# A change to a kernel

A Trainium2 kernel in Tile. Each change is traced through the code before it is run; then its result is given, and at the end why.

## The kernel

This version passes the check below. Parts that the changes do not touch are left out, as marked.

~~~python
import math
from contextlib import ExitStack
import concourse.bass as bass
import concourse.tile as tile
from concourse import mybir
from concourse.bass import ds, ts
from concourse.masks import make_identity
from concourse._compat import with_exitstack
F32 = mybir.dt.float32
I32 = mybir.dt.int32
F32R = mybir.dt.float32r
F8 = mybir.dt.float8e4
AF = mybir.ActivationFunctionType
ALU = mybir.AluOpType
P = 128
EPS = 1e-5
TINY = 2.0**-126
@with_exitstack
def retention_ffn_sandwich(
    ctx: ExitStack,
    tc: tile.TileContext,
    x: bass.AP,
# ... lines 23 to 37 left out
):
    nc = tc.nc
    NT, D = x.shape
    I = gate_w.shape[1]
    NC = D // P
    NI = I // P
    TB = 512
    NS = TB // P
    NB = NT // TB
    Q = 32
    NQ = P // Q
    const = ctx.enter_context(tc.tile_pool(name="const", bufs=1))
    wpool = ctx.enter_context(tc.tile_pool(name="weights", bufs=1))
    xpool = ctx.enter_context(tc.tile_pool(name="x", bufs=2 * NS))
    big = ctx.enter_context(tc.tile_pool(name="big", bufs=1))
    work = ctx.enter_context(tc.tile_pool(name="work", bufs=2))
    small = ctx.enter_context(tc.tile_pool(name="small", bufs=3))
    dram = ctx.enter_context(tc.tile_pool(name="dram", bufs=2 * NS, space=bass.MemoryType.DRAM))
    ps_a = ctx.enter_context(tc.tile_pool(name="ps_a", bufs=1, space=bass.MemoryType.PSUM))
    ps_f = ctx.enter_context(tc.tile_pool(name="ps_f", bufs=2, space=bass.MemoryType.PSUM))
    ps_d = ctx.enter_context(tc.tile_pool(name="ps_d", bufs=1, space=bass.MemoryType.PSUM))
    class InOrder:
        def __init__(self, engine):
            self.engine = engine
        def __getattr__(self, name):
            op = getattr(self.engine, name)
            return lambda *args, **kwargs: tc.keep_in_program_order(op(*args, **kwargs))
    pe, dve, act, pool, sp = (
        InOrder(e) for e in (nc.tensor, nc.vector, nc.scalar, nc.gpsimd, nc.sync)
    )
    def load_x(t, s, queues):
        xt = xpool.tile([P, D], F32, tag="x", name=f"x_{t}_{s}")
        w = D // len(queues)
        for h, queue in enumerate(queues):
            queue.dma_start(xt[:, ts(h, w)], x[ds(t * TB + s * P, P), ts(h, w)])
        return xt
    x_first = [load_x(0, s, [sp, act]) for s in range(NS)]
    def load_const(src, cols, name):
        t = const.tile([P, cols], F32, tag=name, name=name)
        act.dma_start(t, src)
        return t
    def load_square(src, name):
        w = wpool.tile([P, NC, D], F32, tag=name, name=name)
        v = src.rearrange("(c p) f -> p c f", p=P)
        for h in range(2):
            sp.dma_start(w[:, 2 * h : 2 * h + 2, :], v[:, 2 * h : 2 * h + 2, :])
        return w
    beta_sb = load_const(beta, NC, "beta_sb")
    wv_sb = load_square(wvT, "wv_sb")
    wq_sb = load_square(wqT, "wq_sb")
    gamma_sb = load_const(gamma, NC, "gamma_sb")
    lnb_sb = load_const(lnb, NC, "lnb_sb")
# ... lines 90 to 92 left out
    gate_sb = wpool.tile([P, NC, I], F32R, tag="gate_sb", name="gate_sb")
    up_sb = wpool.tile([P, NC, I], F32R, tag="up_sb", name="up_sb")
    down_sb = wpool.tile([P, NI, D], F32R, tag="down_sb", name="down_sb")
# ... lines 96 to 98 left out
    PW = 2 * NC * P
# ... lines 100 to 106 left out
    ident = const.tile([P, P], F32, tag="ident", name="ident")
    make_identity(nc, ident)
    mean_r = const.tile([P, P], F32R, tag="mean_r", name="mean_r")
    mean_w = mean_r.bitcast(F32)
    dve.memset(mean_w, 1.0 / D)
    eps_sb = const.tile([P, 1], F32, tag="eps_sb", name="eps_sb")
    dve.memset(eps_sb, EPS)
    neg_low = const.tile([P, 1], F32, tag="neg_low", name="neg_low")
    dve.memset(neg_low, -(2.0**-6))
    low_unit = const.tile([P, 1], F32, tag="low_unit", name="low_unit")
    dve.memset(low_unit, 1.5 * 2.0**14)
    neg_max = const.tile([P, 1], F32, tag="neg_max", name="neg_max")
    dve.memset(neg_max, -448.0)
    nhalf = const.tile([P, NS], F32, tag="nhalf", name="nhalf")
    dve.memset(nhalf, -0.5)
    carry = const.tile([P, NC], F32, tag="carry", name="carry")
    NF = 2 * NI
    over = const.tile([P, NF], F32, tag="over", name="over")
    total = const.tile([P, 1], F32, tag="total", name="total")
    lam = const.tile([P, NC], F32, tag="lam", name="lam")
    act.activation(lam[:, 0:1], eps_sb, AF.Exp)
    def decay():
        act.activation(lam, beta_sb, AF.Exp, scale=-math.log(2.0))
        dve.tensor_scalar(lam, lam, -1.0, 1.0, ALU.mult, ALU.add)
        dve.tensor_scalar(lam, lam, TINY, 1.0, ALU.max, ALU.min)
    def scratch(n):
        t = big.tile([P, 4, PW], F32, tag="x1n", name=f"scr_{n}", bufs=2)
        return [t[:, j, :] for j in range(4)]
    s0, s1 = scratch(0), scratch(1)
    s2 = work.tile([P, PW], F32, tag="xn", name="scr_2", bufs=1)
    NFIRST = 8
# ... lines 138 to 140 left out
    freed_by = [
        max((m for m in range(n) if places[n][0] in places[m]), default=None)
        for n in range(len(pieces))
    ]
    def as_dst(z, n):
        return z.rearrange("p (a b) -> p a b", a=pieces[n][0].shape[1])
    def load_piece(n):
        sp.dma_start(as_dst(parts[places[n][0]], n), pieces[n][1])
    def round_weights():
        def unit(n):
            w, c = (parts[k] for k in places[n])
            dve.tensor_scalar(c.bitcast(I32), w.bitcast(I32), 0x7F800000, None, ALU.bitwise_and)
            open_units.append((n, c))
        def finish(n):
            w, c = (parts[k] for k in places[n])
            if any(m == n for m, _ in open_units):
                units()
            dve.tensor_tensor(w, w, c, ALU.add)
            yield
            dve.tensor_tensor(pieces[n][0], as_dst(w, n), as_dst(c, n), ALU.subtract)
            for m in range(n + 1, len(pieces)):
                if freed_by[m] == n:
                    load_piece(m)
            yield
        unit(0)
        yield
        for n in range(len(pieces)):
            if n + 1 < len(pieces):
                unit(n + 1)
                yield
            yield from finish(n)
    open_units = []
    rounding = round_weights()
    def units():
        while open_units:
            _, c = open_units.pop(0)
            act.activation(c, c, AF.Relu, bias=neg_low)
            act.activation(c, c, AF.Identity, scale=1.5 * 2.0**20, bias=low_unit)
    def rounds(n, now=True):
        for _ in range(n):
            next(rounding, None)
            if now:
                units()
    def find_over():
        k = 0
        for j in range(4):
            for w in (gate_sb, up_sb, down_sb):
                v = w[:, ts(j, NI // 4), :] if w is down_sb else w[:, :, ts(j, I // 4)]
                for sign in (1.0, -1.0):
                    tag = "ret" if k >= 6 else "xn"
                    seen = work.tile(list(v.shape), F8, tag=tag, name=f"seen_{k}", bufs=2 if k >= 6 else 1)
                    act.activation(
                        seen, v.bitcast(F32), AF.Relu, bias=neg_max, scale=sign,
                        accum_out=over[:, k : k + 1], saturate=False,
                    )
                    k += 1
                    yield
    search = find_over()
    def pass_over():
        dve.reduce_sum(total, over, mybir.AxisListType.X)
        po = ps_tile("over_all")
        pe.matmul(po[:, :1], mean_w, total, start=True, stop=True)
        dve.tensor_scalar(total, po[:, :1], 3e38, 3e38, ALU.mult, ALU.mult)
        dve.tensor_scalar(total, total, 0.0, None, ALU.mult)
        dve.tensor_scalar(ds_sb, ds_sb, total, None, ALU.add)
    def stats(src, mv):
        st = small.tile([P, 6], F32, tag="st", name="st")
        dve.bn_stats(st, src)
        dve.bn_aggr(mv, st)
    def rstd_in_place(var, n):
        pool.tensor_scalar(var, var, EPS, 1.0, ALU.add, ALU.mult)
        pool.tensor_tensor(var, var, nhalf[:, :n], ALU.pow)
    def moments(src):
        mv = small.tile([P, 2], F32, tag="mv", name="mv")
        stats(src, mv)
        rstd_in_place(mv[:, 1:2], 1)
        return mv
    def center_scale(dst, src, mv):
        dve.tensor_scalar(dst, src, mv[:, 0:1], mv[:, 1:2], ALU.subtract, ALU.mult)
    def shift_scale(dst, src, mv):
        nb = small.tile([P, 1], F32, tag="nb", name="nb", bufs=1)
        act.activation(nb, mv[:, 0:1], AF.Identity, scale=-1.0)
        act.activation(nb, nb, AF.Identity, scale=mv[:, 1:2])
        act.activation(dst, src, AF.Identity, bias=nb, scale=mv[:, 1:2])
    def project(po, w, col, parts, tokens=slice(None)):
        out = po.rearrange("p (g j) -> p g j", j=Q) if len(parts[0].shape) == 4 else po
        for c in range(NC):
            for h, part in enumerate(parts):
                pe.matmul(
                    out[:, tokens], w[:, c, ts(col, P)], part[:, c, tokens],
                    start=(c == 0 and h == 0), stop=(c == NC - 1 and h == len(parts) - 1),
                )
    homes = {"pa0": ps_a, "pa1": ps_a, "pf": ps_f, "pd0": ps_d, "pd1": ps_d, "pd2": ps_d, "pd3": ps_d}
    pa_turn = [1]
    def ps_tile(name, home="pa"):
        if home == "pa":
            pa_turn[0] = 1 - pa_turn[0]
            home = f"pa{pa_turn[0]}"
        elif home[:2] == "pa":
            pa_turn[0] = int(home[2])
        return homes[home].tile([P, TB], F32, tag=home, name=name)
    def turn(src, name, home="pa"):
        pt = ps_tile(name, home).rearrange("p (c j) -> p c j", c=NC)
        for c in range(NC):
            pe.transpose(pt[:, c, :], src[:, ts(c, P)], ident)
        return pt
    def turn_by_blocks(dst, src, tag, name):
        t = work.tile([P, NQ, NC, Q], F32, tag=tag, name=name)
        dve.transpose(t, src.rearrange("p (c a i) -> p a c i", c=NC, a=NQ))
        m = dram.tile([P, NQ, NC, Q], F32, tag="turn", name=f"m{name}", bufs=2)
        for b in range(NQ):
            sp.dma_start(
                m[:, b].rearrange("(a i) c j -> i a (c j)", a=NQ),
                t[ts(b, Q)].rearrange("i a c j -> i a (c j)"),
            )
        sp.dma_start(dst, m)
    FAST = 3
    H = TB // 2
    order = [("v", j) for j in (1, 6, 2, 7, 4, 5, 3)]
    order += [("q", j) for j in (1, 6, 2, 7, 4, 5, 3)]
    order += [("g", j) for j in (1, 2, 6, 7, 4, 5, 3)]
    banks = {"v": {1: 0, 6: 1, 5: 0}, "q": {1: 1, 6: 0, 5: 1}, "g": {1: 0, 6: 0, 5: 1}}
    squares = {"v": (wvT, wv_sb), "q": (wqT, wq_sb), "g": (wgT, lambda: wg_sb)}
    operands = {}
    def weight_sums():
        for k, (src, w) in squares.items():
            w = w() if callable(w) else w
            v = src.rearrange("(c p) f -> p c f", p=P)
            a11, a12, a21, a22 = (w[:, i : i + 2, o : o + H] for o in (0, H) for i in (0, 2))
            operands[k] = {1: v[:, 0:2, 0:H], 2: v[:, 2:4, 0:H], 4: v[:, 2:4, H:D]}
            done = {}
            for j, x, y, op in (
                (5, a21, a22, ALU.add), (6, 5, a11, ALU.subtract),
                (7, a11, a21, ALU.subtract), (3, a12, 6, ALU.subtract),
            ):
                t = work.tile([P, D], F32, tag="tok", name=f"sum_{k}{j}", bufs=4)
                done[j] = t.rearrange("p (c f) -> p c f", c=2)
                x, y = (done[o] if isinstance(o, int) else o for o in (x, y))
                dve.tensor_tensor(done[j], x, y, op)
                operands[k][j] = dram.tile([P, 2, H], F32, tag=f"sum_{k}{j}", name=f"dsum_{k}{j}", bufs=1)
                sp.dma_start(operands[k][j], done[j])
                yield
    sums = weight_sums()
    RING = 4
    total_products = len(order) * (NB - FAST)
    fetched = [0]
    def fetch_weights():
        n = fetched[0]
        if n < total_products:
            k, j = order[n % len(order)]
            sp.dma_start(w_ring[:, n % RING], operands[k][j])
            fetched[0] += 1
    class Retention:
        def __init__(self, t, xt=None):
            self.t = t
            self.xt = xt or [load_x(t, s, [sp]) for s in range(NS)]
            self.mv = small.tile([P, NS, 2], F32, tag="mv4", name=f"mv4_{t}", bufs=2)
            self.pv, self.pq, self.pg, self.ret, self.g = {}, {}, {}, {}, {}
            self.po, self.mvo, self.x1n, self.ptx, self.kept = {}, {}, {}, {}, {}
            self.center = shift_scale if t < 2 else center_scale
            self.fast = t >= FAST
            self.made = 0
        def stats(self, s):
            stats(self.xt[s], self.mv[:, s, :])
        def rstd(self, s=None):
            if s is None:
                rstd_in_place(self.mv[:, :, 1], NS)
            else:
                rstd_in_place(self.mv[:, s, 1:2], 1)
        def new_xnT(self):
            self.xnT = big.tile([P, TB // Q, NC, Q], F32, tag="xnT", name=f"xnT_{self.t}")
            self.by_chunk = self.xnT.rearrange("p g c j -> p c g j")
        def shift(self):
            mean, rstd = self.mv[:, :, 0], self.mv[:, :, 1]
            pool.tensor_scalar(mean, mean, -1.0, 1.0, ALU.mult, ALU.mult)
            pool.tensor_tensor(mean, mean, rstd, ALU.mult)
        def norm_x(self, s, shifted=False):
            if self.t < 3:
                xn = work.tile([P, D], F32, tag="tok", name=f"xn_{self.t}_{s}", bufs=4)
            else:
                self.pair = work.tile([P, 2, D], F32, tag="xn", name=f"xn_{self.t}_{s}", bufs=1)
                xn = self.pair[:, 0, :]
            if shifted:
                mean, rstd = self.mv[:, s, 0:1], self.mv[:, s, 1:2]
                act.activation(xn, self.xt[s], AF.Identity, bias=mean, scale=rstd)
            else:
                center_scale(xn, self.xt[s], self.mv[:, s, :])
            self.x1n[s] = xn
        def turn_x(self, s, home="pa"):
            self.ptx[s] = turn(self.x1n.pop(s), f"ptx_{self.t}_{s}", home)
        def keep_x(self, s, copy=act.copy):
            copy(self.by_chunk[:, :, ts(s, NQ)], self.ptx.pop(s).rearrange("p c (b j) -> p c b j", j=Q))
        def send_x(self, s):
            if s == 0:
                self.m = dram.tile([TB, D], F32, tag="turn_x", name=f"mx_{self.t}", bufs=2)
            if self.t < 3:
                sq = work.tile([P, D], F32, tag="ret", name=f"xs_{self.t}_{s}")
            else:
                sq = self.pair[:, 1, :]
            dve.transpose(
                sq.rearrange("p (a c j) -> p a c j", a=NQ, c=NC),
                self.x1n.pop(s).rearrange("p (c a i) -> p a c i", c=NC, a=NQ),
            )
            sp.dma_start(self.m[ts(s, P), :], sq)
        def fetch_x(self):
            for a in range(NQ):
                sp.dma_start(
                    self.xnT[ts(a, Q)].rearrange("p g c j -> p g (c j)"),
                    self.m[:, ts(a, P)].rearrange("(g i) f -> i g f", i=Q),
                )
        def input_sums(self, *which):
            x = self.by_chunk
            b11, b12, b21, b22 = (
                x[:, i : i + 2, g : g + TB // Q // 2, :] for i in (0, 2) for g in (0, TB // Q // 2)
            )
            ts_ = [t_sums[:, k].rearrange("p c (g j) -> p c g j", j=Q) for k in range(4)]
            self.right = {1: b11, 2: b21, 3: b22, 5: ts_[0], 6: ts_[1], 7: ts_[2], 4: ts_[3]}
            ops = {1: (ts_[0], b12, b11), 2: (ts_[1], b22, ts_[0]), 3: (ts_[2], b22, b12), 4: (ts_[3], b21, ts_[1])}
            for k in which:
                dst, x, y = ops[k]
                pool.tensor_tensor(dst, x, y, ALU.subtract)
        def products(self, n=1):
            for _ in range(n):
                self.product()
        def product(self):
            k, j = order[self.made]
            n = (self.t - FAST) * len(order) + self.made
            self.made += 1
            w = w_ring[:, n % RING]
            if j in (1, 6, 5):
                bank = ps_tile(f"p{k}{j}_{self.t}", f"pa{banks[k][j]}").rearrange("p (c f) -> p c f", c=2)
                if j == 6:
                    self.bank_b = bank
                else:
                    self.bank_a = bank
            bank = self.bank_b if j in (6, 7, 4) else self.bank_a
            for o in range(2):
                out_ = bank[:, o]
                if len(self.right[j].shape) == 4:
                    out_ = out_.rearrange("p (g j) -> p g j", j=Q)
                for c in range(2):
                    pe.matmul(
                        out_, w[:, c, ts(o, P)], self.right[j][:, c],
                        start=(j in (1, 6, 5) and o == 0 and c == 0), stop=True,
                        skip_group_check=True,
                    )
            fetch_weights()
            c12, p1, s167 = (mids[:, m] for m in (1, 2, 3))
            if j == 1:
                act.copy(p1, bank)
            elif j == 6:
                dve.tensor_tensor(c12, bank, p1, ALU.add)
            elif j == 7:
                dve.tensor_tensor(s167, bank, p1, ALU.add)
            elif j == 2:
                self.take(k, 0, 0, bank)
            elif j == 4:
                dve.tensor_tensor(p1, bank, p1, ALU.add)
                self.take(k, 1, 0, p1)
            elif j == 5:
                dve.tensor_tensor(s167, bank, s167, ALU.add)
                self.take(k, 1, 1, s167)
            else:
                dve.tensor_tensor(c12, bank, c12, ALU.add)
                self.take(k, 0, 1, c12)
        def take(self, k, o, h, src):
            if k == "v":
                if o == h == 0:
                    self.y = big.tile([P, NC, TB], F32, tag="y", name=f"y_{self.t}")
                first = (self.t * TB) % seq == 0
                for c in (2 * o, 2 * o + 1):
# ... lines 412 to 415 left out
                    dve.tensor_tensor_scan(
                        self.y[:, c, ts(h, H)], lam[:, c : c + 1].to_broadcast([P, H]),
                        src[:, c - 2 * o], start, ALU.mult, ALU.add,
                    )
                if h:
                    dve.tensor_copy(carry[:, ts(o, 2)], self.y[:, ts(o, 2), TB - 1])
            elif k == "q":
                y = self.y[:, ts(o, 2), ts(h, H)]
                dve.tensor_tensor(y, src, y, ALU.mult)
                if o == h == 0:
                    self.sum = work.tile([P, TB], F32, tag="rstd", name=f"ysum_{self.t}", bufs=1)
                to = self.sum[:, ts(h, H)]
                if o == h:
                    pool.tensor_tensor(to, y[:, 0], y[:, 1], ALU.add)
                else:
                    pool.tensor_tensor(to, to, y[:, 0], ALU.add)
                    pool.tensor_tensor(to, to, y[:, 1], ALU.add)
            else:
                act.activation(mids[:, 2 * o + h], src, AF.Silu)
        def v(self, c, home="pa", tokens=slice(None)):
            if c not in self.pv:
                self.pv[c] = ps_tile(f"pv_{self.t}_{c}", home)
            project(self.pv[c], wv_sb, c, [self.by_chunk], tokens)
        def scan(self, c):
            home = big if self.t == 1 and c > 1 else work
            tag, bufs = ("fuse", 3) if home is big else ("ret", 2)
            self.ret[c] = ret = home.tile([P, TB], F32, tag=tag, name=f"ret_{self.t}_{c}", bufs=bufs)
            first = (self.t * TB) % seq == 0
            dve.tensor_tensor_scan(
                ret,
                lam[:, c : c + 1].to_broadcast([P, TB]),
                self.pv.pop(c),
                0.0 if first else carry[:, c : c + 1],
                ALU.mult,
                ALU.add,
            )
            dve.tensor_copy(carry[:, c : c + 1], ret[:, TB - 1 : TB])
        def q(self, c, home="pa", tokens=slice(None)):
            if c not in self.pq:
                self.pq[c] = ps_tile(f"pq_{self.t}_{c}", home)
            project(self.pq[c], wq_sb, c, [self.by_chunk], tokens)
        def y_of(self, c):
            if c == 0:
                self.y = big.tile([P, NC, TB], F32, tag="y", name=f"y_{self.t}")
                self.sum = work.tile([P, TB], F32, tag="rstd", name=f"ysum_{self.t}", bufs=1)
            y = self.y
            dve.tensor_tensor(y[:, c, :], self.pq.pop(c), self.ret.pop(c), ALU.mult)
            if c == 1:
                pool.tensor_tensor(self.sum, y[:, 0, :], y[:, 1, :], ALU.add)
            elif c > 1:
                pool.tensor_tensor(self.sum, self.sum, y[:, c, :], ALU.add)
        def halves(self):
            self.hi, self.lo = (
                work.tile([P, TB], F32R, tag="ret", name=f"half_{self.t}") for _ in range(2)
            )
            act.copy(self.hi, self.sum)
            dve.tensor_tensor(self.lo, self.sum, self.hi, ALU.subtract)
        def average(self, dst):
            if self.t == 0:
                pe.matmul(dst, mean_w, self.sum, start=True, stop=True)
            else:
                pe.matmul(dst, mean_r, self.hi, start=True, stop=False)
                pe.matmul(dst, mean_r, self.lo, start=False, stop=True)
        def mean(self):
            self.mu = ps_tile(f"mu_{self.t}", "pa1" if self.fast else "pa")
            self.average(self.mu)
        def center_y(self):
            y = self.y
            self.sum = work.tile([P, TB], F32, tag="rstd", name=f"sqsum_{self.t}", bufs=1)
            for c in range(NC):
                dve.tensor_tensor(y[:, c, :], y[:, c, :], self.mu, ALU.subtract)
                if c == 0:
                    act.activation(self.sum, y[:, 0, :], AF.Square)
                else:
                    sq = work.tile([P, TB], F32, tag="ret", name=f"sq_{self.t}_{c}")
                    act.activation(sq, y[:, c, :], AF.Square)
                    pool.tensor_tensor(self.sum, self.sum, sq, ALU.add)
        def var(self):
            var = ps_tile(f"var_{self.t}", "pa1" if self.fast else "pa")
            self.average(var)
            self.sum = work.tile([P, TB], F32, tag="rstd", name=f"rstd_{self.t}", bufs=1)
            act.activation(self.sum, var, AF.Sqrt, bias=eps_sb)
        def rstd_y(self):
            dve.reciprocal(self.sum, self.sum)
        def gate(self, c, home="pa"):
            self.pg[c] = ps_tile(f"pg_{self.t}_{c}", home)
            project(self.pg[c], wg_sb, c, [self.by_chunk])
        def silu(self, c):
            home = big if self.t == 0 and c == 3 else work
            tag = "fuse" if home is big else "sg"
            self.g[c] = home.tile([P, TB], F32, tag=tag, name=f"g_{self.t}_{c}", bufs=3)
            act.activation(self.g[c], self.pg.pop(c), AF.Silu)
        def g_of(self, c, home="pa"):
            self.gate(c, home)
            self.silu(c)
        def scale_y(self, c):
            y = self.y
            dve.scalar_tensor_tensor(
                y[:, c, :], y[:, c, :], gamma_sb[:, c : c + 1], self.sum, ALU.mult, ALU.mult
            )
        def gate_y(self, c):
            y = self.y[:, c, :]
            if self.fast:
                y = y.rearrange("p (h f) -> p h f", h=2)
                g = mids[:, 2 * (c // 2) : 2 * (c // 2) + 2, c % 2, :]
            else:
                g = self.g.pop(c)
            dve.scalar_tensor_tensor(y, y, lnb_sb[:, c : c + 1], g, ALU.add, ALU.mult)
        def z(self, c):
            self.scale_y(c)
            self.gate_y(c)
        def o(self, s, home="pa"):
            self.po[s] = ps_tile(f"po_{self.t}_{s}", home)
            for c in range(NC):
                pe.matmul(
                    self.po[s], self.y[:, c, ts(s, P)], wo_sb[:, c, :],
                    start=(c == 0), stop=(c == NC - 1),
                )
        def o_moments(self, s):
            self.mvo[s] = moments(self.po[s])
        def x1_of(self, s):
            self.x1n[s] = work.tile([P, D], F32, tag="tok", name=f"x1n_{self.t}_{s}", bufs=4)
            self.center(self.x1n[s], self.po.pop(s), self.mvo[s])
            pool.tensor_tensor(self.xt[s], self.xt[s], self.x1n[s], ALU.add)
            self.kept[s] = dram.tile([P, D], F32, tag="kept", name=f"kept_{self.t}_{s}")
            sp.dma_start(self.kept[s], self.xt[s])
        def x1_moments(self, s):
            self.mvo[s] = moments(self.xt[s])
        def x1n_of(self, s):
            self.center(self.x1n[s], self.xt[s], self.mvo.pop(s))
        def new_x1nT(self):
            self.x1nT = big.tile(
                [P, 2, NC, TB], F32R, tag="x1n", name=f"x1nT_{self.t}", bufs=2
            )
            self.pt = {}
        def turn_x1n(self, s, home="pa"):
            self.pt[s] = turn(self.x1n.pop(s), f"pt1_{self.t}_{s}", home)
        def move_x1n(self, s):
            x1n = self.x1n.pop(s)
            dst = x1n.rearrange("p (b c j) -> p b c j", b=NQ, c=NC)
            turn_by_blocks(dst, x1n, "ret", f"xs1_{self.t}_{s}")
            self.pt[s] = dst.rearrange("p b c j -> p c b j")
        def part(self, h, s):
            part = self.x1nT[:, h, :, ts(s, P)]
            if len(self.pt[s].shape) == 4:
                part = part.rearrange("p c (b j) -> p c b j", j=Q)
            return part
        def upper_of(self, s):
            act.copy(self.part(0, s), self.pt[s])
        def rest_of(self, s):
            dve.tensor_tensor(self.part(1, s), self.pt[s], self.part(0, s), ALU.subtract)
            self.pt.pop(s)
    class Ffn:
        def __init__(self, a):
            self.t, self.kept = a.t, a.kept
            self.parts = [a.x1nT[:, 0], a.x1nT[:, 1]]
            self.f, self.g = {}, {}
            self.last = self.t == NB - 1
            self.lag = 4 if self.last else 2
            if self.last:
                self.more = [
                    big.tile([P, 2, 2, TB], F32R, tag=tag, name=f"more_{tag}") for tag in ("xnT", "y")
                ]
        def gate(self, i):
            pg = ps_f.tile([P, TB], F32, tag="pf", name=f"pfg_{self.t}_{i}")
            project(pg, gate_sb, i, self.parts)
            self.g[i] = work.tile([P, TB], F32, tag="sg", name=f"gate_{self.t}_{i}", bufs=3)
            act.activation(self.g[i], pg, AF.Silu, scale=gs_sb[:, i : i + 1])
        def up(self, i):
            self.pu = ps_f.tile([P, TB], F32, tag="pf", name=f"pfu_{self.t}_{i}")
            project(self.pu, up_sb, i, self.parts)
        def fuse(self, i):
            g = self.g[i]
            dve.scalar_tensor_tensor(g, self.pu, us_sb[:, i : i + 1], g, ALU.mult, ALU.mult)
            k = i % 7
            if self.last and k > 2:
                f = self.more[(k - 3) // 2][:, (k - 3) % 2, :, :]
            else:
                f = big.tile([P, 2, TB], F32R, tag="fuse", name=f"fuse_{self.t}_{i}", bufs=3)
            act.copy(f[:, 0, :], g)
            self.f[i] = f
        def rest(self, i):
            f = self.f[i]
            dve.tensor_tensor(f[:, 1, :], self.g.pop(i), f[:, 0, :], ALU.subtract)
        def sums(self):
            self.pds = [ps_tile(f"pd_{self.t}_{s}", f"pd{s}") for s in range(NS)]
        def down(self, i, tokens=None):
            f = self.f[i]
            for s in range(NS) if tokens is None else tokens:
                for h in range(2):
                    pe.matmul(
                        self.pds[s], f[:, h, ts(s, P)], down_sb[:, i, :],
                        start=(i == 0 and h == 0), stop=(i == NI - 1 and h == 1),
                    )
        def fetch(self):
            self.x1 = []
            for s in range(NS):
                x1 = xpool.tile([P, D], F32, tag="x", name=f"x1_{self.t}_{s}")
                sp.dma_start(x1, self.kept[s])
                self.x1.append(x1)
            self.d = [None] * NS
            self.mv = small.tile([P, NS, 2], F32, tag="mv4", name=f"mvd_{self.t}", bufs=2)
        def scale(self, s):
            self.d[s] = work.tile([P, D], F32, tag="tok", name=f"d_{self.t}_{s}", bufs=4)
            dve.tensor_tensor(self.d[s], self.pds[s], ds_sb, ALU.mult)
        def stats(self, s):
            stats(self.d[s], self.mv[:, s, :])
        def rstd(self, s=None):
            if s is None:
                rstd_in_place(self.mv[:, :, 1], NS)
            else:
                rstd_in_place(self.mv[:, s, 1:2], 1)
        def shift(self):
            mean, rstd = self.mv[:, :, 0], self.mv[:, :, 1]
            pool.tensor_scalar(mean, mean, -1.0, 1.0, ALU.mult, ALU.mult)
            pool.tensor_tensor(mean, mean, rstd, ALU.mult)
        def norm_shifted(self, s):
            mean, rstd = self.mv[:, s, 0:1], self.mv[:, s, 1:2]
            act.activation(self.d[s], self.d[s], AF.Identity, bias=mean, scale=rstd)
        def rstd_by_root(self, s):
            var = self.mv[:, s, 1:2]
            act.activation(var, var, AF.Sqrt, bias=eps_sb)
            dve.reciprocal(var, var)
        def norm(self, s, center=center_scale):
            center(self.d[s], self.d[s], self.mv[:, s, :])
        def add(self, s, engine=pool):
            if engine is dve and s == NS - 1:
                return self.add_halves(s)
            engine.tensor_tensor(self.d[s], self.d[s], self.x1[s], ALU.add)
            if self.t == 0:
                late[s] = dram.tile([P, D], F32, tag="late", name=f"late_{s}", bufs=NS)
                sp.dma_start(late[s], self.d[s])
            else:
                self.store(s)
        def add_halves(self, s):
            for h, queue in enumerate((sp, act)):
                cols = ts(h, D // 2)
                dve.tensor_tensor(self.d[s][:, cols], self.d[s][:, cols], self.x1[s][:, cols], ALU.add)
                queue.dma_start(out[ds(self.t * TB + s * P, P), cols], self.d[s][:, cols])
        def store(self, s):
            sp.dma_start(out[ds(self.t * TB + s * P, P), :], self.d[s])
    late = {}
    def fetch_late():
        for s in range(NS):
            d = work.tile([P, D], F32, tag="tok", name=f"late_{s}", bufs=4)
            sp.dma_start(d, late[s])
            late[s] = d
    def store_late():
        for s in range(NS):
            act.activation(late[s], late[s], AF.Identity, bias=total)
            sp.dma_start(out[ds(s * P, P), :], late[s])
    def warm(n):
        for _ in range(n):
            pe.matmul(idle, mean_w, mean_w, start=True, stop=True)
    idle = ps_d.tile([P, P], F32, tag="pd0", name="idle")
    for n in range(4):
        load_piece(n)
    wg_sb = load_square(wgT, "wg_sb")
    a = Retention(0, x_first)
    a.new_xnT()
    warm(14)
    early, later = slice(0, TB // Q // 2), slice(TB // Q // 2, TB // Q)
    a.stats(0)
    a.rstd(0)
    for s in range(NS):
        if s + 1 < NS:
            a.stats(s + 1)
            a.rstd(s + 1)
        a.norm_x(s)
        a.turn_x(s)
        a.keep_x(s)
# ... lines 687 to 696 left out
    a.v(0, "pf", later)
    a.scan(0)
    rounds(2)
    a.v(1, "pf", later)
    a.scan(1)
    a.q(0)
    a.y_of(0)
    rounds(2)
    a.q(1)
    a.y_of(1)
    rounds(2)
    a.v(2, "pf")
    a.scan(2)
    rounds(2)
    a.q(2)
    a.y_of(2)
    rounds(2)
    a.v(3, "pf")
    a.scan(3)
    rounds(1)
    b.stats(0)
    a.q(3)
    a.y_of(3)
    for s in range(1, NS):
        b.stats(s)
    b.rstd()
    b.shift()
    a.g_of(0, "pf")
    a.mean()
    a.center_y()
    a.g_of(1, "pf")
    for s in range(NS):
        b.norm_x(s, True)
    rounds(6, now=False)
    a.gate(2, "pf")
    b.new_xnT()
# ... lines 733 to 748 left out
    b.v(1, "pf")
    b.scan(0)
    b.v(2)
    b.scan(1)
    rounds(3)
    b.v(3, "pf")
    b.scan(2)
    rounds(1)
    b.scan(3)
    a.o(0, "pd0")
    a.o_moments(0)
    rounds(1)
    a.x1_of(0)
    a.o(1, "pd1")
# ... lines 763 to 789 left out
    a.rest_of(1)
    b.y_of(0)
    a.rest_of(2)
    rounds(3, now=False)
    a.turn_x1n(3)
    a.upper_of(3)
    b.q(2, "pd0", early)
    units()
    a.rest_of(3)
    b.y_of(1)
    look = [2, 2, 2, 0, 1, 3, 3, 3, 2, 2, 2, 2]
    l = None
    for t in range(NB):
        f, n = Ffn(a), None
        fast = b is not None and b.fast
        for i in range(NI):
            if t > 0 and (t > 1 or i):
                (f if i else l).rest((i - 1) % NI)
            if t == 0 and i == 0:
                n = Retention(2)
                rounds(3, now=False)
            if l and i == 0:
                l.fetch()
            if l and i == 2:
                for s in range(NS if b else NS // 2):
                    l.scale(s)
            if l and not b and i == 3:
                for s in range(NS // 2, NS):
                    l.scale(s)
            if l and b and not fast and i == 3:
                l.norm(0)
                l.add(0)
                l.norm(1)
                l.add(1)
            if l and not b and i in (6, 7):
                for s in range(2 * i - 12, 2 * i - 10):
                    l.norm(s)
                    l.add(s)
            if fast and i == 3:
                l.stats(3)
                l.rstd()
                l.shift()
            if n and i == 6 and t > 0:
                n.stats(2)
                n.stats(3)
                n.rstd()
                if n.fast:
                    n.shift()
            if b and not fast and i == 5:
                b.z(0)
            if b and i >= 8:
                b.x1_moments(i - 8)
            f.gate(i)
            if t == 0 and i in (5, 6):
                n.norm_x(2 * i - 10, True)
                n.norm_x(2 * i - 9, True)
            for _ in range(look[i] // 2 if t == 1 else 0):
                next(search)
            if fast and i in (0, 1, 2, 3, 4, 5, 6):
                b.product()
            if fast and i == 2:
                l.stats(0)
            if fast and i == 4:
                l.norm_shifted(2)
                l.norm_shifted(3)
            if fast and i == 6:
                b.gate_y(2)
                b.gate_y(3)
            if b and t == 0 and i < 2:
                b.q(i + 2, tokens=slice(None) if i else later)
                b.y_of(i + 2)
            if b and not fast and t > 0 and i < 3:
                b.v(i + 1)
                b.scan(i + 1)
            if l and b and not fast and i == 2:
                l.stats(0)
                l.stats(1)
            if b and not fast and i == 3:
                b.halves()
                units()
                if t == 0:
                    rounds(3, now=False)
                b.g_of(0)
                b.mean()
                b.center_y()
                if t == 0:
                    n.stats(3)
                    n.rstd()
                    n.shift()
            if b and not fast and i == 4:
                b.halves()
                if t == 0:
                    rounds(3, now=False)
                b.g_of(1)
                b.var()
            if b and not fast and i == 5:
                b.g_of(2)
                b.z(1)
            if b and not fast and i == 6:
                b.g_of(3)
                b.z(2)
                if t == 0:
                    b.z(3)
            if b and 7 <= i <= 10:
                b.o(i - 7)
            if b and i == 8:
                b.new_x1nT()
            if b and i >= 8:
                b.x1n_of(i - 8)
            if b and 8 <= i < 11:
                b.move_x1n(i - 8)
            if b and i >= 9:
                b.upper_of(i - 9)
            if b and 7 <= i <= 10:
                b.o_moments(i - 7)
            if n and n.fast and i == 11:
                n.input_sums(1, 2)
            units()
            f.up(i)
            f.fuse(i)
            if b and not fast and i == 4:
                b.rstd_y()
            if n and i == 11:
                if n.fast:
                    n.products(2)
                else:
                    n.v(0)
                    n.scan(0)
                b.turn_x1n(3, "pf")
                b.upper_of(3)
            if fast and i < 6:
                b.product()
            if fast and i == 2:
                l.stats(1)
            if fast and i == 3:
                b.halves()
                l.norm_shifted(0)
# ... lines 927 to 939 left out
            if t == 0:
                if i < 8 and i != 3:
                    rounds(3, now=False)
                f.rest(i)
                if i < 3:
                    n.stats(i)
            for _ in range((look[i] + 1) // 2 if t == 1 else 0):
                next(search)
            if l and b and not fast and i == 2:
                l.stats(2)
                l.stats(3)
                l.rstd()
            if l and not b and i in (4, 5):
                l.stats(2 * i - 8)
                l.stats(2 * i - 7)
                if i == 5:
                    l.rstd()
            if l and b and not fast and i == 3:
                l.norm(2)
                l.add(2)
                l.norm(3)
                l.add(3)
            if b and not fast and t > 0 and i < 3:
                b.q(i + 1)
                b.y_of(i + 1)
            if b and not fast and i == 6 and t > 0:
                b.z(3)
            if n and i == 5 and t == 1:
                n.stats(0)
                n.stats(1)
            if n and i == 6:
                n.new_xnT()
            if b and 7 <= i <= 10:
                b.x1_of(i - 7)
            if b and i >= 9:
                b.rest_of(i - 9)
            if n and t > 0 and 6 <= i <= 9:
                n.norm_x(i - 6, n.fast)
                n.send_x(i - 6)
            if t == 0 and i in (5, 6):
                n.send_x(2 * i - 10)
                n.send_x(2 * i - 9)
            if n and i == (9 if t else 7):
                n.fetch_x()
            if b and n and i == 11:
                b.rest_of(3)
            if n and i == 11:
                if n.fast:
                    n.product()
                    n.input_sums(3, 4)
                else:
                    n.q(0)
                    n.y_of(0)
            if i == f.lag:
                f.sums()
            if f.lag <= i < (NI if b else NI - 1):
                f.down(i - f.lag)
            elif l and i < 2 and (b or i == 0):
                l.down(NI - 2 + i if b else NI - 1)
            if b and not n and i == 11:
                b.turn_x1n(3)
                b.upper_of(3)
                b.rest_of(3)
                f.down(NI - 2)
            if fast and i < 3:
                b.product()
            if fast and i == 2:
                l.stats(2)
            if fast and i == 3:
                b.mean()
                b.center_y()
            if fast and i == 4:
                b.product()
                b.var()
                b.rstd_y()
            if n and n.fast and i == 11:
                n.product()
            if n and t > 1 and i == 5:
                n.stats(0)
                n.stats(1)
            if t == 1 and i < 2:
                for _ in range(6):
                    next(sums, None)
            if t == 1 and i == 6:
                t_sums = wpool.tile([P, 4, 2, H], F32, tag="wv_sb", name="t_sums")
                w_ring = wpool.tile([P, RING, 2, H], F32, tag="wq_sb", name="w_ring")
                mids = wpool.tile([P, 4, 2, H], F32, tag="wg_sb", name="mids")
                for _ in range(RING):
                    fetch_weights()
            if b and i == 4 and 0 < t < NB - 2:
                n = Retention(t + 2)
            if t == 2 and i == 1:
                pass_over()
            if t == 2 and i == 4:
                fetch_late()
            if t == 2 and i == 5:
                store_late()
        l, a, b = f, b, n
    l.fetch()
# ... lines 1039 to 1050 left out
    for s in range(NS):
        l.scale(s)
        l.stats(s)
        l.rstd_by_root(s)
        if s < NS - 1:
            l.norm(s, shift_scale)
    for s in range(NS - 1):
        l.add(s, dve)
    l.norm(3)
    l.add(3, dve)
def kernel(**inputs):
# ... lines 1062 to 1064 left out
    def given(name):
        return _np.asarray(inputs[name])
    def by_partition(a):
        return a.reshape(-1, P).T
    x = given("L0_attn_x")
    B, L, D = x.shape
    beta = given("L0_attn_beta")
    laid = {
        "x": x.reshape(B * L, D),
        "wqT": given("L0_attn_Wq").T,
        "wvT": given("L0_attn_Wv").T,
        "woT": given("L0_attn_Wo").T,
        "wgT": given("L0_attn_Wg").T,
        "gamma": by_partition(given("L0_attn_ln_gamma")),
        "lnb": by_partition(given("L0_attn_ln_beta")),
# ... lines 1080 to 1086 left out
    }
    nc = _bacc.Bacc("TRN2", target_bir_lowering=False, num_devices=1)
    arrays, args = {}, []
    for name, a in laid.items():
        a = _np.ascontiguousarray(a)
        arrays[f"in_{name}"] = a
        args.append(nc.dram_tensor(f"in_{name}", a.shape, mybir.dt.from_np(a.dtype), kind="ExternalInput").ap())
    out = nc.dram_tensor("out_0", (B * L, D), F32, kind="ExternalOutput").ap()
    with tile.TileContext(nc) as tc:
        retention_ffn_sandwich(tc, *args, out, L)
    r = _run(nc, [arrays], core_ids=[0])
    return r.results[0]["out_0"].reshape(B, L, D)
~~~

## The check

Each version is built for the chip and then run in the instruction-level simulator with its race detector on. The run must end, and the outputs must be finite and agree with the reference within bounds. A version can fail by a data race, a semaphore race, a deadlock, NaN or inf, wrong values, a read of memory that it has not written, or a refusal by the build. The simulator fills memory that was never written with NaN and refuses most reads of bytes that still belong to an earlier tile. Tile gives a tile its slot at its first write; tiles of one tag take their slots in the order in which the code first writes them, while other ready work may be reordered; a deadlock over slots is found when the kernel is built.

## Change 1, to the kernel above

~~~diff
--- before.py
+++ after.py
@@ -198,11 +198,15 @@
     search = find_over()
     def pass_over():
         dve.reduce_sum(total, over, mybir.AxisListType.X)
+        yield
         po = ps_tile("over_all")
         pe.matmul(po[:, :1], mean_w, total, start=True, stop=True)
+        yield
         dve.tensor_scalar(total, po[:, :1], 3e38, 3e38, ALU.mult, ALU.mult)
         dve.tensor_scalar(total, total, 0.0, None, ALU.mult)
         dve.tensor_scalar(ds_sb, ds_sb, total, None, ALU.add)
+        yield
+    passing = pass_over()
     def stats(src, mv):
         st = small.tile([P, 6], F32, tag="st", name="st")
         dve.bn_stats(st, src)
@@ -254,33 +258,33 @@
                 t[ts(b, Q)].rearrange("i a c j -> i a (c j)"),
             )
         sp.dma_start(dst, m)
-    FAST = 3
+    FAST = 2
     H = TB // 2
     order = [("v", j) for j in (1, 6, 2, 7, 4, 5, 3)]
     order += [("q", j) for j in (1, 6, 2, 7, 4, 5, 3)]
     order += [("g", j) for j in (1, 2, 6, 7, 4, 5, 3)]
     banks = {"v": {1: 0, 6: 1, 5: 0}, "q": {1: 1, 6: 0, 5: 1}, "g": {1: 0, 6: 0, 5: 1}}
-    squares = {"v": (wvT, wv_sb), "q": (wqT, wq_sb), "g": (wgT, lambda: wg_sb)}
+    squares = {"v": (wvT, wv_sb), "q": (wqT, wq_sb)}
     operands = {}
-    def weight_sums():
-        for k, (src, w) in squares.items():
-            w = w() if callable(w) else w
-            v = src.rearrange("(c p) f -> p c f", p=P)
-            a11, a12, a21, a22 = (w[:, i : i + 2, o : o + H] for o in (0, H) for i in (0, 2))
-            operands[k] = {1: v[:, 0:2, 0:H], 2: v[:, 2:4, 0:H], 4: v[:, 2:4, H:D]}
-            done = {}
-            for j, x, y, op in (
-                (5, a21, a22, ALU.add), (6, 5, a11, ALU.subtract),
-                (7, a11, a21, ALU.subtract), (3, a12, 6, ALU.subtract),
-            ):
-                t = work.tile([P, D], F32, tag="tok", name=f"sum_{k}{j}", bufs=4)
-                done[j] = t.rearrange("p (c f) -> p c f", c=2)
-                x, y = (done[o] if isinstance(o, int) else o for o in (x, y))
-                dve.tensor_tensor(done[j], x, y, op)
-                operands[k][j] = dram.tile([P, 2, H], F32, tag=f"sum_{k}{j}", name=f"dsum_{k}{j}", bufs=1)
-                sp.dma_start(operands[k][j], done[j])
-                yield
-    sums = weight_sums()
+    def weight_sums(k):
+        src, w = squares[k]
+        v = src.rearrange("(c p) f -> p c f", p=P)
+        a11, a12, a21, a22 = (w[:, i : i + 2, o : o + H] for o in (0, H) for i in (0, 2))
+        operands[k] = {1: v[:, 0:2, 0:H], 2: v[:, 2:4, 0:H], 4: v[:, 2:4, H:D]}
+        done = {}
+        for j, x, y, op in (
+            (5, a21, a22, ALU.add), (6, 5, a11, ALU.subtract),
+            (7, a11, a21, ALU.subtract), (3, a12, 6, ALU.subtract),
+        ):
+            t = work.tile([P, D], F32, tag="tok", name=f"sum_{k}{j}", bufs=4)
+            done[j] = t.rearrange("p (c f) -> p c f", c=2)
+            x, y = (done[o] if isinstance(o, int) else o for o in (x, y))
+            pool.tensor_tensor(done[j], x, y, op)
+        return done
+    def keep_sums(k, done):
+        for j, t in done.items():
+            operands[k][j] = dram.tile([P, 2, H], F32, tag=f"sum_{k}{j}", name=f"dsum_{k}{j}", bufs=1)
+            sp.dma_start(operands[k][j], t)
     RING = 4
     total_products = len(order) * (NB - FAST)
     fetched = [0]
@@ -671,6 +675,7 @@
     for n in range(4):
         load_piece(n)
     wg_sb = load_square(wgT, "wg_sb")
+    squares["g"] = wgT, wg_sb
     a = Retention(0, x_first)
     a.new_xnT()
     warm(14)
@@ -816,11 +821,6 @@
             if l and not b and i == 3:
                 for s in range(NS // 2, NS):
                     l.scale(s)
-            if l and b and not fast and i == 3:
-                l.norm(0)
-                l.add(0)
-                l.norm(1)
-                l.add(1)
             if l and not b and i in (6, 7):
                 for s in range(2 * i - 12, 2 * i - 10):
                     l.norm(s)
@@ -833,8 +833,7 @@
                 n.stats(2)
                 n.stats(3)
                 n.rstd()
-                if n.fast:
-                    n.shift()
+                n.shift()
             if b and not fast and i == 5:
                 b.z(0)
             if b and i >= 8:
@@ -847,6 +846,8 @@
                 next(search)
             if fast and i in (0, 1, 2, 3, 4, 5, 6):
                 b.product()
+            if t == 2 and i == 1:
+                next(passing)
             if fast and i == 2:
                 l.stats(0)
             if fast and i == 4:
@@ -858,28 +859,22 @@
             if b and t == 0 and i < 2:
                 b.q(i + 2, tokens=slice(None) if i else later)
                 b.y_of(i + 2)
-            if b and not fast and t > 0 and i < 3:
-                b.v(i + 1)
-                b.scan(i + 1)
-            if l and b and not fast and i == 2:
-                l.stats(0)
-                l.stats(1)
+            if t == 0 and i < 3:
+                k = "vqg"[i]
+                done = weight_sums(k)
             if b and not fast and i == 3:
                 b.halves()
                 units()
-                if t == 0:
-                    rounds(3, now=False)
+                rounds(3, now=False)
                 b.g_of(0)
                 b.mean()
                 b.center_y()
-                if t == 0:
-                    n.stats(3)
-                    n.rstd()
-                    n.shift()
+                n.stats(3)
+                n.rstd()
+                n.shift()
             if b and not fast and i == 4:
                 b.halves()
-                if t == 0:
-                    rounds(3, now=False)
+                rounds(3, now=False)
                 b.g_of(1)
                 b.var()
             if b and not fast and i == 5:
@@ -888,8 +883,7 @@
             if b and not fast and i == 6:
                 b.g_of(3)
                 b.z(2)
-                if t == 0:
-                    b.z(3)
+                b.z(3)
             if b and 7 <= i <= 10:
                 b.o(i - 7)
             if b and i == 8:
@@ -902,21 +896,19 @@
                 b.upper_of(i - 9)
             if b and 7 <= i <= 10:
                 b.o_moments(i - 7)
-            if n and n.fast and i == 11:
-                n.input_sums(1, 2)
+            if n and i == 11:
+                n.input_sums(2)
             units()
             f.up(i)
             f.fuse(i)
-            if b and not fast and i == 4:
+            if t == 0 and i == 4:
                 b.rstd_y()
             if n and i == 11:
-                if n.fast:
-                    n.products(2)
-                else:
-                    n.v(0)
-                    n.scan(0)
+                n.products(2)
                 b.turn_x1n(3, "pf")
                 b.upper_of(3)
+            if t == 2 and i == 1:
+                next(passing)
             if fast and i < 6:
                 b.product()
             if fast and i == 2:
@@ -945,28 +937,11 @@
                     n.stats(i)
             for _ in range((look[i] + 1) // 2 if t == 1 else 0):
                 next(search)
-            if l and b and not fast and i == 2:
-                l.stats(2)
-                l.stats(3)
-                l.rstd()
             if l and not b and i in (4, 5):
                 l.stats(2 * i - 8)
                 l.stats(2 * i - 7)
                 if i == 5:
                     l.rstd()
-            if l and b and not fast and i == 3:
-                l.norm(2)
-                l.add(2)
-                l.norm(3)
-                l.add(3)
-            if b and not fast and t > 0 and i < 3:
-                b.q(i + 1)
-                b.y_of(i + 1)
-            if b and not fast and i == 6 and t > 0:
-                b.z(3)
-            if n and i == 5 and t == 1:
-                n.stats(0)
-                n.stats(1)
             if n and i == 6:
                 n.new_xnT()
             if b and 7 <= i <= 10:
@@ -974,7 +949,7 @@
             if b and i >= 9:
                 b.rest_of(i - 9)
             if n and t > 0 and 6 <= i <= 9:
-                n.norm_x(i - 6, n.fast)
+                n.norm_x(i - 6, True)
                 n.send_x(i - 6)
             if t == 0 and i in (5, 6):
                 n.send_x(2 * i - 10)
@@ -984,12 +959,8 @@
             if b and n and i == 11:
                 b.rest_of(3)
             if n and i == 11:
-                if n.fast:
-                    n.product()
-                    n.input_sums(3, 4)
-                else:
-                    n.q(0)
-                    n.y_of(0)
+                n.product()
+                n.input_sums(3, 4)
             if i == f.lag:
                 f.sums()
             if f.lag <= i < (NI if b else NI - 1):
@@ -1012,15 +983,16 @@
                 b.product()
                 b.var()
                 b.rstd_y()
-            if n and n.fast and i == 11:
+            if n and i == 10:
+                n.input_sums(1)
+            if n and i == 11:
                 n.product()
+            if t == 0 and i < 3:
+                keep_sums(k, done)
             if n and t > 1 and i == 5:
                 n.stats(0)
                 n.stats(1)
-            if t == 1 and i < 2:
-                for _ in range(6):
-                    next(sums, None)
-            if t == 1 and i == 6:
+            if t == 0 and i == 7:
                 t_sums = wpool.tile([P, 4, 2, H], F32, tag="wv_sb", name="t_sums")
                 w_ring = wpool.tile([P, RING, 2, H], F32, tag="wq_sb", name="w_ring")
                 mids = wpool.tile([P, 4, 2, H], F32, tag="wg_sb", name="mids")
@@ -1028,8 +1000,8 @@
                     fetch_weights()
             if b and i == 4 and 0 < t < NB - 2:
                 n = Retention(t + 2)
-            if t == 2 and i == 1:
-                pass_over()
+            if t == 2 and i == 0:
+                next(passing)
             if t == 2 and i == 4:
                 fetch_late()
             if t == 2 and i == 5:
~~~

### Trace

1. The diff, hunk by hunk.
- `pass_over` becomes a generator `passing` in three stages. It touches `total`, `over`, one `pa` PSUM tile and `ds_sb`.
- `FAST` goes from 3 to 2. `weight_sums(k)` runs on `pool` into four `tok` tiles, and `keep_sums` stores them to DRAM tags `sum_{k}{j}`.
- `squares["g"]` is set after `wg_sb` is loaded.
- The non-fast `l.norm`/`l.add` at i==3 is removed.
- `n.shift()` at i==6, t>0 becomes unconditional.
- `next(passing)` is added at t==2, i==1, after `b.product()`.
- The non-fast v/scan/stats blocks are removed, `weight_sums` runs at t==0, i<3, and the `t == 0` guards are dropped.
- `b.z(3)` is unguarded.
- `input_sums(2)` and `n.products(2)` run for every n at i==11, and a second `next(passing)` is added.
- The non-fast l stats/norm, `b.q`, `b.z(3)` and `if n and i == 5 and t == 1: n.stats(0); n.stats(1)` are removed.
- `norm_x(..., True)`, then `n.product()` and `input_sums(3, 4)` unguarded.
- `input_sums(1)` moves to i==10, `keep_sums` runs at t==0, `t_sums`/`w_ring`/`mids` move to t==0, i==7, and the first `next(passing)` is at t==2, i==0.

2. Roles per trip. At t=0: a=R0, b=R1 (not fast), n=R2 (made at i==0, now fast). At t=1: b=R2, so `fast` is true, and n=R3 is made at the end of i==4 when `0 < t < NB - 2`. At t=2: b=R3, n=R4. The value of NB is not printed. The passing code has `FAST = 3` with weight sums at t==1, which only serve a purpose if R3 exists, so NB is at least 4. The non-fast path now runs only at t=0, which makes the dropped `t == 0` guards equivalent.

3. Who writes `mv` for each n? `self.mv` is a `[P, NS, 2]` tile with tag `mv4`, bufs=2, and `stats(s)` writes `self.mv[:, s, :]` through `bn_aggr`.
- R2 at t=0: `if i < 3: n.stats(i)` covers s=0,1,2, and `n.stats(3)` at i==3 precedes `n.rstd()`. All four are written.
- R4 at t=2: `if n and t > 1 and i == 5` writes s=0,1, and i==6 writes s=2,3. All four are written.
- R3 at t=1: the old writer of s=0,1 was `if n and i == 5 and t == 1`, which the diff deletes. The remaining block keeps its guard as an unchanged context line, `if n and t > 1 and i == 5:`, and 1 > 1 is false.

4. Does another line write R3's `mv[:, 0:2, :]`? The printed `n.stats` calls are `n.stats(2)`, `n.stats(3)` at i==6; the `b and not fast and i == 3` block, which does not run at t=1; `n.stats(i)` under `if t == 0`; and the `t > 1` block. None covers s=0,1 at t=1. Lines 927 to 939 are left out. The diff does not change them, and the passing version wrote these statistics at t==1 in the printed block now removed, so the printed lines show no replacement.

5. The first read. At t=1, i=6 the code runs `n.stats(2)`, `n.stats(3)`, then `n.rstd()` with s=None, which is `rstd_in_place(self.mv[:, :, 1], NS)`. Its first instruction, `pool.tensor_scalar(var, var, EPS, 1.0, ALU.add, ALU.mult)`, reads element 1 of all four rows s, at byte offsets 4, 12, 20 and 28 of the 32 bytes per partition. Only offsets 16 to 31 were written under `mv4_3`. Offsets 4 and 12 were not.

6. What those bytes hold. First writes of tag `mv4` in order: `mv4_0`, `mv4_1`, `mv4_2` (t=0, i=0), `mvd_0` (t=1, i=2, `l.stats(0)`), `mv4_3` (t=1, i=6). With two slots, the fifth tile reuses a slot that an earlier tile wrote in all four rows. The bytes therefore still belong to an earlier tile, and the simulator refuses such a read. Slot availability: `mv4_2` is last read by `norm_x` at t=0, i=5,6, so a slot is free and no wait cycle arises. This fault occurs on every schedule.

7. Could something stop the build or run earlier? First the `tok` tag, bufs=4. At t=0, i=0 four `sum_v*` tiles take all slots. Sum 6 reads sum 5 and sum 3 reads sum 6, so four are live at most, which fits. Are earlier `tok` tiles still held? `a.rest_of(3)` precedes the loop and R1's `xn` tiles were turned before `b.v`. `keep_sums` at the end of the same i releases the slots before i=1. The `sp` stores wait on `pool`, and the `pool` sums wait on those stores and on loaded weights. R2's `xn` tiles at i=5,6 come after the g sums of i=2 are stored.

8. Operand legality for the new `pool.tensor_tensor`: `w` slices and `done` tiles are SBUF fp32, and no PSUM operand appears. All operands start at partition 0 with the same partition per lane, and Tile tracks the read-after-write.

9. Reuse of `wv_sb`, `wq_sb`, `wg_sb` (bufs=1) at t=0, i=7. Last readers: `wv_sb` by the sums at i=0, `wq_sb` by `b.q(3)` and the sums at i=1, `wg_sb` by `b.g_of(3)` at i=6. First writes: `w_ring` at the end of i=7, `t_sums` at i=10, `mids` at i=11. Each comes after the last reader. Each tile is 4·2·256·4 = 8 KiB, equal to the square's 4·512·4. `fetch_weights` at i=7 reads `operands["v"][1, 6, 2, 7]`, all set at i=0.

10. `input_sums`. `fetch_x` is at i=7 (t=0) or i=9, before `input_sums(1)` at i=10 writes `ts_[0]`. Sum 2 at i=11 reads `ts_[0]`. Products v1, v6 need b11 and `ts_[1]`, v2 needs b21, and v7 follows `input_sums(3, 4)`. For t≥1, b's last use of `t_sums` is a product at i≤6, ahead of the overwrite at i=10.

11. `passing` at t=2. `reduce_sum` runs at the end of i=0, after the 24 `search` steps of t=1 (`look` sums to 24 = NF). At i=1 b's products are q2, then the `over_all` matmul, then the evacuation, then q7. Counting from 4 made at i=11: i=0 gives v4, v5, v3 plus any in the left-out lines, so the exact product at that point is not fixed by printed lines. A slot conflict on `pa0`/`pa1` there is possible: `over_all` takes the bank opposite `pa_turn`. If three products run at i=0, then q1 opens `pa1`, `over_all` takes `pa0` and is read before q6 requests `pa0`, which corrects the q2/q7 labels above and shows no cycle. `ds_sb` is updated at i=1, before `l.scale` at i=2.

12. The `take` start value for R2's first scan is in left-out lines 412 to 415. `carry` is written by R1's `scan(c)` for all four chunks before the loop.

13. Weighing. The build-time risks (steps 7, 9, 11) close on printed lines, with a small residue in the left-out product lines. The missing `n.stats(0)`, `n.stats(1)` for R3 is certain whenever R3 exists, and it is met at t=1, i=6, before anything in step 11 executes. The forecast is a refused read of `mv4_3` bytes still belonging to an earlier tile.

Verdict before the run: it reads memory that it has not written, or goes out of bounds (chance of passing: 4 in 100).

### Result

The version read memory that it had not written, or went out of bounds.

~~~text
RuntimeError: Attempt to read data for sbuf tensor mv4_3_1843 (id: 258) accessed memory that's potentially conflicting with
  - mv4_2_678 (line 301, id: 115)
~~~

## Trying a fix

Steps 3 to 6 of the trace found this fault: `mv4_3_1843` (id 258) is the tile whose rows 0 and 1 go unwritten before `n.rstd()`, and the message's `mv4_2_678` (line 301, id 115) is the earlier tile on its slot. The surviving guard `t > 1` must admit t=1.

~~~diff
--- before.py
+++ after.py
@@ -990,5 +990,5 @@
             if t == 0 and i < 3:
                 keep_sums(k, done)
-            if n and t > 1 and i == 5:
+            if n and t > 0 and i == 5:
                 n.stats(0)
                 n.stats(1)
~~~

R3 exists from the end of i==4, so all four rows of `mv4_3` are written before `n.rstd()` at i==6, while t=0 keeps its own writers. The x loads may wait for the adds of `l`, likely in left-out lines, but the fast trip at t=2 has the same order. `over_all` takes `pa0` after q1 on `pa1` and is read before q6. What remains is a second fault in the first fast trip. Chance of passing: 83 in 100.

The patched version passed the check.

The run confirms that admitting t=1 to the surviving guard supplies the two rows and that no second fault shows in the check; the patched version was not run on a chip. The patch cures the fault and takes back no other part of the change. That the loads of R3 wait for the adds of `l` was a guess at left-out lines, marked likely; the pass shows only that no deadlock follows.

## Why change 1 failed

The rule, from the check and the message: most reads of bytes that still belong to an earlier tile are refused, and this one was. Before the change the deleted `t == 1` block wrote these rows. On a chip (not run), the failing code would normalise 256 tokens of block 3 with values derived from R2's leftovers, so the output would be wrong.

The trace in hindsight. Steps 3 and 5 decided it. Step 11 has two false statements. "q2, then the `over_all` matmul ... then q7": the order is q1, `over_all`, q6, q2, as the step partly corrected. "not fixed by printed lines": printed products total 4+7+6+3+1 = 21 = `len(order)`, which fixes it. Step 4 rested on left-out lines and step 2 inferred NB; the message confirms that R3 exists, and the patched version confirms that the unwritten rows were those two. Step 12 left the scan start to unseen lines. The pass closes the doubts of steps 7, 9, 11 and 12 for the check.

To carry over. When a change merges loop paths and deletes a block guarded on one trip, list for each trip which calls still write all the bytes of a tile that a later instruction reads, and test the surviving guards with that trip's number.
